# A change to a kernel

A Trainium2 kernel in Tile for eight cores. Each change is traced through the code before it is run; then its result is given, and at the end why.

## The inputs

From the reference program:

~~~python
kernel_name = 'mk_recurrent_d2_jaxref_r4_f5de78'
~~~

The reference program's inputs, by name, type and shape, before any split over the cores:

~~~text
L0_attn_x: bfloat16 [8, 512, 256]
L0_attn_w_qkv: bfloat16 [768, 256]
L0_attn_w_swiglu: bfloat16 [512, 256]
L0_attn_w_out: bfloat16 [256, 256]
L0_ffn_router_w1: bfloat16 [256, 128]
L0_ffn_router_w2: bfloat16 [128, 16]
L0_ffn_w1: bfloat16 [16, 256, 512]
L0_ffn_w2: bfloat16 [16, 256, 512]
L0_ffn_w3: bfloat16 [16, 512, 256]
L1_attn_ln_scale: bfloat16 [256]
L1_attn_ln_bias: bfloat16 [256]
L1_attn_wq: bfloat16 [256, 256]
L1_attn_wk: bfloat16 [256, 256]
L1_attn_wv: bfloat16 [256, 256]
L1_ffn_Wr: bfloat16 [256, 8]
L1_ffn_rb: bfloat16 [8]
L1_ffn_W1: bfloat16 [8, 256, 512]
L1_ffn_W2: bfloat16 [8, 512, 256]
L1_ffn_W3: bfloat16 [8, 256, 512]
L1_ffn_Ws1: bfloat16 [256, 512]
L1_ffn_Ws2: bfloat16 [512, 256]
L1_ffn_Ws3: bfloat16 [256, 512]
~~~

## The kernel

This version passes the check below. Parts that the changes do not touch are left out, as marked.

~~~python
import contextlib
import concourse.bass as bass
import concourse.tile as tile
from concourse import mybir
from concourse.libnrt import PhysicalAddress, logical_to_physical_core_id
from concourse.masks import make_identity
from concourse.replica_groups import get_dma_mask_from_physical
BF = mybir.dt.bfloat16
F32 = mybir.dt.float32
I32 = mybir.dt.int32
A = mybir.AluOpType
AF = mybir.ActivationFunctionType
AX = mybir.AxisListType
P = 128
def input_shard_spec():
    return {"L0_attn_x": (("core_a", "core_b", "hbm"), None, None)}
WHY = "counts, indices masked to 3 bits and a flag cannot leave their ranges"
class LazyWts:
    def __init__(self, lst, r):
        self.lst, self.r = lst, r
    def __getitem__(self, j):
        return self.lst[self.r][j]
def rev(ap, n):
    pat = [list(s) for s in ap.ap]
    return bass.AP(ap.tensor, ap.offset + (n - 1), [pat[0], [-1, n]])
def kernel(tc, ins, outs):
    nc = tc.nc
    V, S, T, G, SP = nc.vector, nc.scalar, nc.tensor, nc.gpsimd, nc.sync
    out = outs[0]
    ins = {k: v[:] for k, v in ins.items()}
    with tc.sbuf_pool(name="const", bufs=1) as cp, tc.sbuf_pool(name="work", bufs=1) as wp, tc.sbuf_pool(name="we", bufs=8) as wep:
        cur_pool = [wp]
        def W(shape, dt, name):
            return cur_pool[0].tile(shape, dt, name=name, tag=name)
# ... lines 35 to 40 left out
        wq_r = cp.tile([P, 6, 256], BF, name="wq_r")
        SP.dma_start(out=wq_r[:], in_=ins["L0_attn_w_qkv"].rearrange("(j p) d -> p j d", p=P))
        rw1 = cp.tile([P, 2, 128], BF, name="rw1")
        SP.dma_start(out=rw1[:], in_=ins["L0_ffn_router_w1"].rearrange("(k p) f -> p k f", p=P))
        rw2 = cp.tile([P, 32], BF, name="rw2")
        V.memset(rw2[:], 0.0)
        SP.dma_start(out=rw2[:, 0:16], in_=ins["L0_ffn_router_w2"])
        wsg_r = cp.tile([P, 4, 256], BF, name="wsg_r")
        SP.dma_start(out=wsg_r[:], in_=ins["L0_attn_w_swiglu"].rearrange("(j p) d -> p j d", p=P))
        wo_r = cp.tile([P, 2, 256], BF, name="wo_r")
        SP.dma_start(out=wo_r[:], in_=ins["L0_attn_w_out"].rearrange("(j p) d -> p j d", p=P))
        ew = []
        def load_pair(s1_, s2_, s3_):
            ts = []
            for nm, s_, pat in (("w1s", s1_, 0), ("w2s", s2_, 0), ("w3s", s3_, 1)):
                n = s_.shape[0]
                t_ = wep.tile([P, 2, 1024], BF, name=nm, tag=nm)
                if pat == 0:
                    v_ = t_[:, 0:n].rearrange("p e (k f) -> p e k f", k=2)
                else:
                    v_ = t_[:, 0:n].rearrange("p e (k f) -> p e k f", k=4)
                SP.dma_start(out=v_, in_=s_.rearrange("e (k p) f -> p e k f", p=P))
                ts.append(v_)
            return ts
# ... lines 65 to 67 left out
        wqk = cp.tile([P, 2, 2, 256], BF, name="wqk")
        SP.dma_start(out=wqk[:, 0], in_=ins["L1_attn_wq"].rearrange("(k p) e -> p k e", p=P))
        SP.dma_start(out=wqk[:, 1], in_=ins["L1_attn_wk"].rearrange("(k p) e -> p k e", p=P))
        wv = cp.tile([P, 2, 256], BF, name="wv")
        SP.dma_start(out=wv[:], in_=ins["L1_attn_wv"].rearrange("(k p) e -> p k e", p=P))
        lnT = cp.tile([P, 2, 2], BF, name="lnT")
# ... lines 74 to 76 left out
        lnTf = cp.tile([P, 2, 2], F32, name="lnTf")
        G.tensor_copy(lnTf[:], lnT[:])
        lnb = cp.tile([P, 2, 256], BF, name="lnb")
        SP.dma_start(out=lnb[:, 0], in_=ins["L1_attn_ln_scale"].partition_broadcast(P))
        SP.dma_start(out=lnb[:, 1], in_=ins["L1_attn_ln_bias"].partition_broadcast(P))
        rbb = cp.tile([P, 8], BF, name="rbb")
        SP.dma_start(out=rbb[:], in_=ins["L1_ffn_rb"].partition_broadcast(P))
        wr = cp.tile([P, 2, 8], BF, name="wr")
# ... lines 85 to 88 left out
        ident = cp.tile([P, P], BF, name="ident")
        make_identity(nc, ident[:])
        ones = cp.tile([P, P], BF, name="ones")
        V.memset(ones[:], 1.0)
        tri = cp.tile([P, P], BF, name="tri")
# ... lines 94 to 96 left out
        iota1 = cp.tile([P, 1, 64], BF, name="iota1")
        G.iota(iota1[:, 0, :], pattern=[[1, 64]], base=1, channel_multiplier=0, allow_small_or_imprecise_dtypes=True)
        S.preload_act_table_set("natural_log_exp_and_others")
        cst = cp.tile([P, 4], F32, name="cst")
        V.memset(cst[:, 0:1], 1e-6)
        V.memset(cst[:, 1:2], 1.1920929e-07)
        V.memset(cst[:, 2:3], 1.0)
        hmask = cp.tile([P, 8], F32, name="hmask")
        V.tensor_reduce(hmask[:], ident[:].rearrange("p (h d) -> p h d", d=16), AX.X, A.add)
        emask = cp.tile([P, 2], F32, name="emask")
        V.tensor_reduce(emask[:], hmask[:].rearrange("p (j t) -> p t j", t=2), AX.X, A.add)
        rev7 = cp.tile([1, 8], F32, name="rev7")
        G.iota(rev7[:], pattern=[[-1, 8]], base=7, channel_multiplier=0, allow_small_or_imprecise_dtypes=True)
        mhalf = cp.tile([P, 16], F32, name="mhalf")
        V.memset(mhalf[:], -0.5)
        V.memset(mhalf[:, 12:16], 0.125)
        def rsq(o, i):
            G.tensor_tensor(out=o, in0=i, in1=mhalf[:, 0 : i.shape[-1]], op=A.pow)
        def ln_stats(src, name):
            st = W([P, 4, 6], F32, name + "st")
            mv = W([P, 4, 2], F32, name + "mv")
            for i in range(4):
                V.bn_stats(out=st[:, i], in_=src[:, i])
                V.bn_aggr(out=mv[:, i], in_=st[:, i])
            return mv
        with tc.psum_pool(name="ps0", bufs=8) as pp, tc.sbuf_pool(name="work0", bufs=1) as wp0, tc.sbuf_pool(
            name="rot0", bufs=2
        ) as rp:
            cur_pool[0] = wp0
            def PS(shape, dt=F32):
                return pp.tile(shape, dt, name="ps", tag="ps")
            with tc.manual_schedule(engines={mybir.EngineType.Activation, mybir.EngineType.PE}):
                EPS = 1.1920929e-07
                mv = ln_stats(xt, "l0")
                vv = W([P, 8], F32, "vv")
                V.tensor_scalar(vv[:, 0:4], mv[:, :, 1], 1e-5, None, A.add)
                V.tensor_scalar(vv[:, 4:8], mv[:, :, 1], 1.0 + EPS, EPS * 1e-5, A.mult, A.add)
                rr = W([P, 8], F32, "rr")
                lrr = W([P, 8], F32, "lrr")
                S.activation(lrr[:], vv[:], AF.Ln)
                S.activation(rr[:], lrr[:], AF.Exp, scale=-0.5)
                S.preload_act_table_set("exp_and_others")
                xn = W([P, 4, 256], BF, "xn")
                for i in range(4):
                    V.tensor_scalar(xn[:, i], xt[:, i], mv[:, i, 0:1], rr[:, i : i + 1], A.subtract, A.mult)
                wqT = cp.tile([P, 2, 768], BF, name="wqT")
                wsgT = cp.tile([P, 2, 512], BF, name="wsgT")
                woT = cp.tile([P, 2, 256], BF, name="woT")
                for k in range(2):
                    t = PS([P, 6, 128], BF)
                    for j in range(6):
                        T.transpose(t[:, j], wq_r[:, j, k * 128 : k * 128 + 128], ident[:])
                    S.copy(wqT[:, k], t[:].rearrange("p j c -> p (j c)"))
                xnT = W([P, 2, 512], BF, "xnT")
                t = PS([P, 2, 4, 128], BF)
                for i in range(4):
                    for k in range(2):
# ... lines 154 to 156 left out
                for k in range(2):
                    for j in range(4):
                        T.transpose(t[:, k, j], wsg_r[:, j, k * 128 : k * 128 + 128], ident[:])
                V.tensor_copy(wsgT[:].rearrange("p k c -> p (k c)"), t[:].rearrange("p k j c -> p (k j c)"))
                hp = PS([P, 512])
                for k in range(2):
                    T.matmul(hp[:], rw1[:, k], xnT[:, k], start=k == 0, stop=k == 1)
                hth = W([P, 512], BF, "hth")
                S.activation(hth[:], hp[:], AF.Tanh, scale=0.5)
                S.preload_act_table_set("natural_log_exp_and_others")
                hs = W([P, 512], BF, "hs")
                V.scalar_tensor_tensor(hs[:], hth[:], 1.0, hp[:], A.add, A.mult)
                lg = PS([64, 256])
                def logits():
                    t = PS([P, 2, 2, 128], BF)
                    for k in range(2):
                        for j in range(2):
                            T.transpose(t[:, k, j], wo_r[:, j, k * 128 : k * 128 + 128], ident[:])
                    V.tensor_copy(woT[:].rearrange("p k c -> p (k c)"), t[:].rearrange("p k j c -> p (k j c)"))
                    for h in range(2):
                        T.matmul(lg[32 * h : 32 * h + 32], rw2[:], hs[:, h * 256 : h * 256 + 256], start=True, stop=True)
# ... lines 178 to 187 left out
                ncc = W([P, 4, 2], F32, "ncc")
                G.tensor_scalar(ncc[:, :, 0], cc[:], -1.0, None, A.mult)
                G.tensor_copy(ncc[:, :, 1], cc[:])
                G.tensor_tensor(c2[:], ncc[:], ncc[:], A.mult)
                G.tensor_scalar(c2[:], c2[:], 1.0 / 256, None, A.mult)
                junk = W([P, 256], BF, "junk")
                qks = []
                for ii in range(2):
                    vps = PS([P, 2, 256])
                    s2 = slice(2 * ii, 2 * ii + 2)
                    for h in range(2):
                        i = 2 * ii + h
                        qk = PS([P, 2, 256])
                        qks.append(qk)
                        for k in range(2):
                            T.matmul(
                                qk[:].rearrange("p a c -> p (a c)"),
                                xnT[:, k, i * 128 : i * 128 + 128],
                                wqT[:, k, 0:512],
                                start=k == 0,
                                stop=k == 1,
# ... lines 209 to 233 left out
                def cumsum(i):
                    c = PS([P, 2, 256])
                    cs.append(c)
                    for j in range(i):
                        T.matmul(c[:].rearrange("p a c -> p (a c)"), ones[:], wkv[:, j], start=j == 0, stop=False)
                    T.matmul(c[:].rearrange("p a c -> p (a c)"), tri[:], wkv[:, i], start=i == 0, stop=True)
# ... lines 240 to 269 left out
                def denom(i):
                    den = rp.tile([P, 256], F32, name="den", tag="den", bufs=4)
                    S.activation(den[:], cs[i][:, 0], AF.Ln, bias=cst[:, 0:1])
                    kvs = rp.tile([P, 256], BF, name="kvs", tag="kvs", bufs=4)
                    S.copy(kvs[:], cs[i][:, 1])
                    G.tensor_tensor(den[:], den[:], lnq[:, i], A.add)
                    dens.append((den, kvs))
                def gated(i):
                    den, kvs = dens[i]
                    y1 = rp.tile([P, 256], BF, name="y1", tag="y1")
                    S.activation(y1[:], den[:], AF.Exp, scale=-1.0)
                    G.tensor_tensor(yy[:, i], kvs[:], y1[:], A.mult)
# ... lines 282 to 312 left out
                def selh(hf):
                    for i in range(4):
                        V.tensor_tensor(
                            Sel[:, i, 8 * hf : 8 * hf + 8],
                            iota1[:].to_broadcast([P, 8, 64]),
                            posm[:, i, 8 * hf : 8 * hf + 8].unsqueeze(2).to_broadcast([P, 8, 64]),
                            A.is_equal,
                        )
# ... lines 321 to 347 left out
                ST = W([P, 8, 4, 128], BF, "ST")
                def STH(hf):
                    ts = [PS([P, 2, 4, 128], BF) for _ in range(2)]
                    for i in range(4):
                        for q in range(4):
                            T.transpose(
                                ts[q // 2][:, q % 2, i],
                                Sel[:, i, 8 * hf + 2 * q : 8 * hf + 2 * q + 2].rearrange("p e j -> p (e j)"),
                                ident[:],
                            )
                    for a in range(2):
                        V.tensor_copy(ST[:, 4 * hf + 2 * a : 4 * hf + 2 * a + 2], ts[a][:])
# ... lines 360 to 376 left out
                def GU(q):
# ... lines 378 to 392 left out
                    sg = rp.tile([P, 2, 4, 64], BF, name="sg0", tag="sg0")
                    S.activation(sg[:], g[:], AF.Silu)
                    hh = rp.tile([P, 2, 4, 64], BF, name="hh0", tag="hh0")
# ... lines 396 to 410 left out
                def CB(q):
                    for i in range(4):
                        T.matmul(
                            cmb[i // 2][:, i % 2],
                            ST[:, q, i],
                            Yw[:, q],
                            start=q == 0 and i % 2 == 0,
                            stop=q == 7 and i % 2 == 1,
                        )
# ... lines 420 to 439 left out
                for fb in range(2):
# ... lines 441 to 446 left out
                    th = rp.tile([P, 512], BF, name="th5", tag="th5")
# ... lines 448 to 474 left out
                x1 = wp.tile([P, 4, 256], F32, name="x1")
                sx = wp.tile([P, 4], F32, name="sx")
                sq = wp.tile([P, 4], F32, name="sq")
                for ii in range(2):
                    th = rp.tile([P, 2, 256], BF, name="th6", tag="th6")
                    S.activation(th[:], cmb[ii][:], AF.Silu)
                    b = rp.tile([P, 2, 256], BF, name="b6", tag="b6")
# ... lines 482 to 491 left out
                V.scalar_tensor_tensor(
                    junk3[:], x1[:, 3], 1.0, x1[:, 3], A.mult, A.mult, accum_out=sq[:, 3:4]
                )
        with tc.sbuf_pool(name="work1", bufs=1) as wp1, tc.sbuf_pool(
            name="rot1", bufs=2
        ) as rp, contextlib.ExitStack() as es:
            cur_pool[0] = wp1
            every = [wep.tile([P, 2, 1024], BF, name=nm, tag=nm) for nm in ("w1s", "w2s") * 2]
            cc_ = es.enter_context(
                tc.collective(replica_groups=[list(range(8))], shared_outs=[e[:] for e in every], sems=14)
            )
            xn1 = W([P, 4, 256], BF, "xn1")
            zn = W([P, 4, 256], BF, "zn")
            xn2 = W([P, 4, 256], BF, "xn2")
            x1T = W([P, 2, 512], BF, "x1T")
            x2T = W([P, 2, 512], BF, "x2T")
# ... lines 508 to 511 left out
            wsel = W([P, 4, 8], F32, "wsel")
            yacc = W([P, 4, 256], F32, "yacc")
            att = W([P, 4, 256], BF, "att")
            flgi = W([1, 32], I32, "flgi")
            G.memset(va[:], 1.0)
            with tc.psum_pool(name="psc", bufs=2) as pc, tc.psum_pool(name="psf", bufs=4) as pf:
                def PF(shape, dt=F32):
                    return pf.tile(shape, dt, name="pf", tag="pf")
                def expert(wts, chunks, fac, silu=False, late=0):
                    hT = rp.tile([P, 4, 512], BF, name="hT1", tag="hT1")
                    gs = {}
                    def gate(fb):
                        g = PF([P, 512])
                        for k in range(2):
                            T.matmul(g[:], wts[1][:, k, fb * 128 : fb * 128 + 128], x1T[:, k], start=k == 0, stop=k == 1)
                        th = rp.tile([P, 512], BF, name="th7", tag="th5")
                        if silu:
                            S.activation(th[:], g[:], AF.Silu)
                            a = th
                        else:
                            S.activation(th[:], g[:], AF.Tanh, scale=0.5)
                            if fb < late:
                                a = (th, g)
                            else:
                                a = rp.tile([P, 512], BF, name="a7", tag="a5")
                                V.scalar_tensor_tensor(a[:], th[:], 1.0, g[:], A.add, A.mult)
                        gs[fb] = a
                    def up(fb):
                        u = PF([P, 512])
                        for k in range(2):
                            T.matmul(u[:], wts[0][:, k, fb * 128 : fb * 128 + 128], x1T[:, k], start=k == 0, stop=k == 1)
                        if isinstance(gs[fb], tuple):
                            th, g = gs[fb]
                            gu = rp.tile([P, 512], BF, name="gu", tag="a5")
                            V.tensor_tensor(gu[:], g[:], u[:], A.mult)
                            G.scalar_tensor_tensor(hT[:, fb], th[:], 1.0, gu[:], A.add, A.mult)
                        else:
                            V.tensor_tensor(hT[:, fb], gs[fb][:], u[:], A.mult)
                    def down(i):
                        y = PF([P, 256])
                        for fb in range(4):
                            T.matmul(y[:], hT[:, fb, i * 128 : i * 128 + 128], wts[2][:, fb], start=fb == 0, stop=fb == 3)
                        if fac is None:
                            V.tensor_scalar(yacc[:, i], y[:], 0.5, None, A.mult)
                        else:
                            V.scalar_tensor_tensor(yacc[:, i], y[:], fac(i), yacc[:, i], A.mult, A.add)
                    for fb in range(4):
                        chunks.append((0.53, lambda fb=fb: gate(fb)))
                        chunks.append((0.53, lambda fb=fb: up(fb)))
                    for i in range(4):
                        chunks.append((0.53, lambda i=i: down(i)))
                def max_attention():
                    with tc.For_i(0, 16, 1) as hh:
                        qh = rp.tile([16, 2, 512], BF, name="qh", tag="qh", bufs=1)
                        for a in range(2):
                            ps = PF([16, 512])
                            for k in range(2):
                                T.matmul(
                                    ps[:], wqk[:, a, k, bass.ds(hh * 16, 16)], x2T[:, k], start=k == 0, stop=k == 1
                                )
                            V.tensor_copy(qh[:, a], ps[:])
                        for i in range(4):
                            ps = PF([P, 512])
                            T.matmul(ps[:], qh[:, 0, i * 128 : i * 128 + 128], qh[:, 1], start=True, stop=True)
                            nm = rp.tile([P, 4], F32, name="nm", tag="nm", bufs=1)
                            V.tensor_reduce(nm[:, 0:1], ps[:], AX.X, A.max)
                            V.tensor_scalar(nm[:, 1:2], nm[:, 0:1], -1.0 / 16, None, A.mult)
                            pr = rp.tile([P, 512], BF, name="pr", tag="pr", bufs=1)
                            S.activation(
                                pr[:], ps[:], AF.Exp, bias=nm[:, 1:2], scale=1.0 / 16, accum_out=nm[:, 2:3]
                            )
                            V.reciprocal(nm[:, 3:4], nm[:, 2:3])
                            t = PF([P, 4, 128], BF)
                            for kt in range(4):
                                T.transpose(t[:, kt], pr[:, kt * 128 : kt * 128 + 128], ident[:])
                            pt = rp.tile([P, 4, 128], BF, name="pt", tag="pt", bufs=1)
                            V.tensor_copy(pt[:], t[:])
                            o = PF([P, 16])
                            for kt in range(4):
                                T.matmul(
                                    o[:],
                                    pt[:, kt],
                                    va[:, kt, bass.ds(hh, 1), 0:16].rearrange("p h d -> p (h d)"),
                                    start=kt == 0,
                                    stop=kt == 3,
                                )
                            V.tensor_scalar(att[:, i, bass.ds(hh * 16, 16)], o[:], nm[:, 3:4], None, A.mult)
                mean1 = W([P, 4], F32, "mean1")
                V.tensor_scalar(mean1[:], sx[:], 1.0 / 256, None, A.mult)
                var1 = W([P, 4], F32, "var1")
                V.tensor_tensor(var1[:], mean1[:], mean1[:], A.mult)
                V.scalar_tensor_tensor(var1[:], sq[:], 1.0 / 256, var1[:], A.mult, A.subtract)
                V.tensor_scalar(var1[:], var1[:], 0.0, None, A.max)
                vv1 = W([P, 8], F32, "vv1")
                V.tensor_scalar(vv1[:, 0:4], var1[:], 1e-5, None, A.add)
                V.tensor_scalar(vv1[:, 4:8], var1[:], 1.0 + 1e-6, 1e-11, A.mult, A.add)
                rr1 = W([P, 8], F32, "rr1")
                lr1 = W([P, 8], F32, "lr1")
                with tc.manual_schedule(engines={mybir.EngineType.Activation, mybir.EngineType.PE}):
                    S.activation(lr1[:], vv1[:], AF.Ln)
                    S.activation(rr1[:], lr1[:], AF.Exp, scale=-0.5)
                    nb = W([P, 4], F32, "nb")
                    V.scalar_tensor_tensor(nb[:], mean1[:], -1.0, rr1[:, 4:8], A.mult, A.mult)
                    for i in range(4):
                        if i < 3:
                            V.tensor_scalar(
                                zn[:, i], x1[:, i], mean1[:, i : i + 1], rr1[:, 4 + i : 5 + i], A.subtract, A.mult
                            )
                        else:
                            S.activation(
                                zn[:, i], x1[:, i], AF.Identity, bias=nb[:, i : i + 1], scale=rr1[:, 4 + i : 5 + i]
                            )
                    for h in range(2):
                        tz = [PF([P, 2, 128], BF) for _ in range(2)]
                        for a in range(2):
                            for k in range(2):
                                T.transpose(tz[k][:, a], zn[:, 2 * h + a, k * 128 : k * 128 + 128], ident[:])
                        V.tensor_scalar(
                            x2T[:, 0, 256 * h : 256 * h + 256],
# ... lines 631 to 636 left out
                        S.activation(
# ... lines 638 to 640 left out
                            bias=lnTf[:, 1, 1:2],
                            scale=lnTf[:, 0, 1:2],
                        )
                    S.preload_act_table_set("exp_and_others")
                    V.tensor_scalar(xn1[:, 3], x1[:, 3], mean1[:, 3:4], rr1[:, 3:4], A.subtract, A.mult)
                    def proj(g):
                        if g:
                            pk, pq = PF([P, 512]), PF([P, 512])
                            for ps, a in ((pk, 1), (pq, 0)):
                                for k in range(2):
                                    T.matmul(
                                        ps[:], wqk[:, a, k, g * 128 : g * 128 + 128], x2T[:, k], start=k == 0, stop=k == 1
                                    )
                            V.tensor_copy(kT[:, g], pk[:])
                            for a in range(2):
                                V.tensor_scalar(qm[:, g, a], pq[:], emask[:, a : a + 1], None, A.mult)
                            return
                        hs_ = [slice(0, 256), slice(256, 512)]
                        pks, pqs = [], []
                        for h in hs_:
                            pqs.append(PF([P, 256]))
                            pks.append(PF([P, 256]))
                            for ps, a in ((pqs[-1], 0), (pks[-1], 1)):
                                for k in range(2):
                                    T.matmul(ps[:], wqk[:, a, k, 0:128], x2T[:, k, h], start=k == 0, stop=k == 1)
                            V.tensor_scalar(qm[:, 0, 0, h], pqs[-1][:], emask[:, 0:1], None, A.mult)
                            if h.start == 0:
                                V.tensor_copy(kT[:, 0, h], pks[0][:])
                        V.tensor_copy(kT[:, 0, hs_[1]], pks[1][:])
                        for h, pq in zip(hs_, pqs):
                            V.tensor_scalar(qm[:, 0, 1, h], pq[:], emask[:, 1:2], None, A.mult)
                    proj(0)
                    for i in range(3):
                        G.tensor_scalar(xn1[:, i], x1[:, i], mean1[:, i : i + 1], rr1[:, i : i + 1], A.subtract, A.mult)
                    pts = {}
                    def step(g, kt):
                        pts[g, kt] = rp.tile([P, 4, 512], BF, name="pts", tag="pts", bufs=6)
                        sc = [pc.tile([P, 2, 512], F32, name="sc", tag="sc") for _ in range(2)]
                        for h in range(4):
                            T.matmul(
                                sc[h // 2][:, h % 2],
                                kT[32 * h : 32 * h + 32, g // 2, kt * 128 : kt * 128 + 128],
                                qm[32 * h : 32 * h + 32, g // 2, g % 2],
                                start=True,
                                stop=True,
                                tile_position=(32 * h, 0),
                            )
                        for a in range(2):
                            S.activation(pts[g, kt][:, 2 * a : 2 * a + 2], sc[a][:], AF.Exp, scale=1.0 / 16)
                    def pv(g):
                        oT = PF([P, 512])
                        for kt in range(4):
                            for h in range(4):
                                T.matmul(
                                    oT[32 * h : 32 * h + 32],
                                    va[:, kt, 8 * (g // 2) + 2 * h + g % 2],
                                    pts[g, kt][:, h],
                                    start=kt == 0,
                                    stop=kt == 3,
                                    tile_position=(0, 32 * h),
                                )
                        os_ = rp.tile([P, 512], BF, name="os", tag="os")
                        V.tensor_copy(os_[:], oT[:])
                        return os_
                    def pv2(g, os_):
                        t = PF([P, 4, 4, 32], BF)
                        for i in range(4):
                            T.transpose(
                                t[:, i].rearrange("p h d -> p (h d)"), os_[:, i * 128 : i * 128 + 128], ident[:]
                            )
                        rd = rp.tile([P, 4, 4, 1], F32, name="rd", tag="rd")
                        V.reciprocal(rd[:], t[:, :, :, 16:17])
                        V.tensor_tensor(
                            att[:].rearrange("p q (b a t d) -> p q b a t d", b=2, a=4, t=2)[:, :, g // 2, :, g % 2],
                            t[:, :, :, 0:16],
                            rd[:].to_broadcast([P, 4, 4, 16]),
                            A.mult,
                        )
                    steps = [(g, kt) for g in range(4) for kt in range(4)]
                    step(*steps[0])
                    def vproj(ii):
                        ps = PF([P, 2, 16, 16])
                        for h in range(2):
                            i = 2 * ii + h
                            for k in range(2):
                                T.matmul(
                                    ps[:, h].rearrange("p h d -> p (h d)"),
                                    x2T[:, k, i * 128 : i * 128 + 128],
                                    wv[:, k],
                                    start=k == 0,
                                    stop=k == 1,
                                )
                        V.tensor_copy(va[:, 2 * ii : 2 * ii + 2, :, 0:16], ps[:])
                    tx = [PF([P, 4, 128], BF) for _ in range(2)]
                    for i in range(4):
                        for k in range(2):
                            T.transpose(tx[k][:, i], xn1[:, i, k * 128 : k * 128 + 128], ident[:])
                    for k in range(2):
                        V.tensor_copy(x1T[:, k], tx[k][:].rearrange("p i c -> p (i c)"))
# ... lines 740 to 746 left out
                    raw = W([P, 4, 8], F32, "raw")
                    V.tensor_scalar(raw[:], lp[:], 1.0 / 16, None, A.mult)
                    V.tensor_tensor(sel[:], raw[:], rbb[:].unsqueeze(1).to_broadcast([P, 4, 8]), A.add)
                    v8 = W([P, 4, 8], F32, "v8")
# ... lines 751 to 757 left out
                    def extremes():
                        tt = lambda o, a, b, op: G.tensor_tensor(o, a, b, op)
                        for a in range(2):
                            x, y = ext
                            if a:
                                tt(x[:], kT[:], kT[:], A.mult)
                            else:
                                tt(y[:], qm[:, :, 0], qm[:, :, 1], A.add)
                                tt(x[:], y[:], y[:], A.mult)
                            for n in (256, 128):
                                tt(y[:, :, 0:n], x[:, :, 0:n], x[:, :, n : 2 * n], A.add)
                                tt(x[:, :, 0:n], y[:, :, 0:n], y[:, :, 0:n], A.mult)
                            tt(x[:, :, 0:64], x[:, :, 0:64], x[:, :, 64:128], A.add)
                            tt(fin[:, 2 * a : 2 * a + 2], x[:, :, 0:32], x[:, :, 32:64], A.add)
                        for n in (16, 8, 4, 2, 1):
                            tt(fin[:, :, 0:n], fin[:, :, 0:n], fin[:, :, n : 2 * n], A.add)
                        tt(pw[:], fin[:, :, 0], mhalf[:, 12:16], A.pow)
                        tt(pw[:, 2:4], pw[:, 0:2], pw[:, 2:4], A.mult)
                    def guard():
                        qkm = pw[:, 2:4]
                        bnd = PF([1, 2, 8])
                        for g in range(2):
                            T.matmul(bnd[:, g], qkm[:, g : g + 1], hmask[:], start=True, stop=True)
                        bm = W([1, 2], F32, "bm")
                        V.tensor_reduce(bm[:, 0:1], bnd[:].rearrange("p g h -> p (g h)"), AX.X, A.max)
                        V.tensor_scalar(bm[:, 0:1], bm[:, 0:1], 60.0 * 16, -1.0, A.is_le, A.mult)
                        V.tensor_scalar(bm[:, 1:2], bm[:, 0:1], 1.0, None, A.add)
                        V.tensor_copy(flgi[:, 16:17], bm[:, 1:2])
                        V.scalar_tensor_tensor(
                            bm[:, 0:1], bm[:, 1:2], 1024.0, R["key8"][:, 2:3], A.mult, A.max
                        )
                        V.tensor_scalar(bm[:, 1:2], R["key8"][:, 4:5], 7.5, 1024.0, A.is_gt, A.mult)
                        V.tensor_tensor(bm[:, 0:1], bm[:, 0:1], bm[:, 1:2], A.max)
                        V.tensor_copy(flgi[:, 17:18], bm[:, 0:1])
                    rk = []
                    pos1 = W([P, 4, 8], F32, "pos1")
                    pr = W([P, 4, 2], F32, "pr")
                    Sl = W([P, 4, 2, 64], BF, "Sl")
                    Slw = W([P, 4, 2, 64], BF, "Slw")
                    SlT = W([P, 4, 128], BF, "SlT")
                    xg = W([P, 2, 128], BF, "xg")
                    def pick(rs):
                        for r in rs:
                            V.tensor_scalar(
                                wsel[:, :, r : r + 1],
                                w8[:, :, bass.ds(R["idx"][r], 1)],
                                1.0 if r < 4 else 2.0,
                                None,
                                A.mult,
                            )
                    def slots():
                        for a in range(2):
                            V.tensor_copy(pr[:, :, a : a + 1], pos1[:, :, bass.ds(R["idx"][2 + a], 1)])
                        V.tensor_tensor(
                            Sl[:],
                            iota1[:].unsqueeze(1).to_broadcast([P, 4, 2, 64]),
                            pr[:].unsqueeze(3).to_broadcast([P, 4, 2, 64]),
                            A.is_equal,
                        )
                        G.tensor_tensor(Slw[:], Sl[:], wsel[:, :, 2:4].unsqueeze(3).to_broadcast([P, 4, 2, 64]), A.mult)
                    def gather():
                        g = PF([P, 2, 128])
                        for k in range(2):
                            for i in range(4):
                                T.matmul(
                                    g[:, k],
                                    xn1[:, i, k * 128 : k * 128 + 128],
                                    Sl[:, i].rearrange("p a c -> p (a c)"),
                                    start=i == 0,
# ... lines 827 to 833 left out
                    C = {}
                    def cup(which):
                        u = PF([P, 4, 2, 64])
                        for a in range(2):
                            for fb in range(4):
                                for k in range(2):
                                    T.matmul(
                                        u[:, fb, a],
                                        rk[2 + a][which][:, k, fb * 128 : fb * 128 + 128],
                                        xg[:, k, 64 * a : 64 * a + 64],
                                        start=k == 0,
                                        stop=k == 1,
                                    )
                        if which:
                            th = rp.tile([P, 4, 2, 64], BF, name="th7", tag="th5")
                            S.activation(th[:], u[:], AF.Tanh, scale=0.5)
                            C["a"] = rp.tile([P, 4, 2, 64], BF, name="a7", tag="a5")
                            V.scalar_tensor_tensor(C["a"][:], th[:], 1.0, u[:], A.add, A.mult)
                        else:
                            C["h"] = W([P, 4, 2, 64], BF, "ch")
                            V.tensor_tensor(C["h"][:], C["a"][:], u[:], A.mult)
                    def cdown():
                        y = PF([P, 256])
                        for fb in range(4):
# ... lines 858 to 866 left out
                        V.tensor_copy(C["y"][:], y[:])
                    def scatter(ii):
                        o = PF([P, 2, 256])
                        for h in range(2):
                            T.matmul(o[:, h], SlT[:, 2 * ii + h], C["y"][:], start=True, stop=True)
                        sl = slice(2 * ii, 2 * ii + 2)
                        V.tensor_tensor(yacc[:, sl], o[:], yacc[:, sl], A.add)
                    R = {}
                    def load_experts(es_):
                        ts = [wep.tile([P, 2, 1024], BF, name=nm, tag=nm) for nm in ("w1s", "w2s", "w3s")]
                        res = []
                        for a, e in enumerate(es_):
# ... lines 879 to 886 left out
                            res.append(vs_)
                        return res
                    def routing():
                        cnt = PF([1, 32])
                        posp = PF([P, 4, 8])
                        T.matmul(cnt[:], ones[:, 0:1], mk1[:].rearrange("p i e -> p (i e)"), start=True, stop=True)
                        for i in range(4):
                            for j in range(i + 1):
                                T.matmul(
                                    posp[:, i], (tri if j == i else ones)[:], mk1[:, j], start=j == 0, stop=j == i
                                )
                        V.tensor_tensor(pos1[:], posp[:], mk1[:], A.mult)
# ... lines 899 to 911 left out
                    def weights():
# ... lines 913 to 918 left out
                        p8 = W([P, 4, 8], F32, "p8")
                        S.activation(p8[:], tt[:], AF.Exp)
                        sm1 = W([P, 4], F32, "sm1")
                        V.tensor_reduce(sm1[:], p8[:], AX.X, A.add)
                        V.reciprocal(sm1[:], sm1[:])
                        V.tensor_scalar(sm1[:], sm1[:], 0.5, None, A.mult)
                        V.tensor_tensor(w8[:], p8[:], sm1[:].unsqueeze(2).to_broadcast([P, 4, 8]), A.mult)
                        pick(range(4))
                        slots()
                    ex = [[], [], []]
                    expert([w_[:, 0] for w_ in sw], ex[0], None)
                    for r in range(2):
                        expert(LazyWts(rk, r), ex[r + 1], lambda i, r=r: wsel[:, i, r : r + 1])
                    fills = ex[0][:8] + ex[1][:2] + ex[0][8:] + ex[1][2:8]
                    fills += [(0.7, gather)] + ex[2][:4] + [(0.53, lambda: cup(1)), (0.53, lambda: cup(0))]
                    fills += ex[2][4:8] + ex[1][8:] + [(0.6, cdown)] + ex[2][8:10] + [(0.27, lambda: scatter(0))]
                    fills += ex[2][10:] + [(0.27, lambda: scatter(1))]
                    fills.insert(1, (0.2, routing))
                    fills.insert(5, (0.1, weights))
                    fills.insert(9, (1.06, lambda: proj(1)))
                    osd = {}
                    total = sum(c for c, _ in fills) + 3 * 1.5
                    for i in range(4):
                        G.tensor_tensor(xn2[:, i], zn[:, i], lnb[:, 0], A.mult)
                        G.tensor_tensor(xn2[:, i], xn2[:, i], lnb[:, 1], A.add)
                    spent, done = 0.0, 0
                    vproj(1)
                    for n, s_ in enumerate(steps):
                        if n < 2:
                            continue
                        step(*s_)
                        if n == 15:
                            guard()
                        g, kt = s_
                        if g > 0 and kt == 1:
                            osd[g - 1] = pv(g - 1)
                            spent += 1.2
                        if g > 0 and kt == 2:
                            pv2(g - 1, osd[g - 1])
                            spent += 0.3
                        while done < len(fills) and (n == 15 or spent + fills[done][0] / 2 < total * (n - 1) / 13.5):
                            fills[done][1]()
                            spent += fills[done][0]
                            done += 1
                        if n == 5:
                            extremes()
                    pv2(3, pv(3))
                    S.preload_act_table_set("silu_and_others")
                    _, keys = nc.values_load_multi_w_load_instructions(
                        flgi[:, 0:8], min_val=0, max_val=8191, skip_runtime_bounds_check_because=WHY
                    )
                    _, flags = nc.values_load_multi_w_load_instructions(
                        flgi[:, 16:18], min_val=0, max_val=8191, skip_runtime_bounds_check_because=WHY
                    )
                s1 = W([P, 4, 256], BF, "zn")
                def residual():
                    for ii in range(2):
                        sl = slice(2 * ii, 2 * ii + 2)
                        V.tensor_tensor(s1[:, sl], att[:, sl], xn2[:, sl], A.add)
                residual()
                def run_expert(wts, fac):
                    fl = []
                    expert(wts, fl, fac, silu=True)
                    for _, f in fl:
                        f()
                def overflow(r):
                    ov = rp.tile([P, 4], F32, name="ov", tag="ov")
                    V.tensor_scalar(ov[:], pr[:, :, r - 2], 64.0, 2.0, A.is_gt, A.mult)
                    V.tensor_tensor(wsel[:, :, r], wsel[:, :, r], ov[:], A.mult)
                    run_expert(rk[r], lambda i: wsel[:, i, r : r + 1])
                with tc.If(flags[1] > 8 * 64 + 7):
                    with tc.If(keys[2] > 8 * 64 + 7):
                        overflow(2)
                        with tc.If(keys[3] > 8 * 64 + 7):
                            overflow(3)
                    with tc.If(keys[4] > 7):
                        pick(range(4, 8))
                        for r in (4, 6):
                            for a, wts in enumerate(load_experts(R["idx"][r : r + 2])):
                                run_expert(wts, lambda i, r=r + a: wsel[:, i, r : r + 1])
                    with tc.If(flags[0] > 0):
                        max_attention()
                        residual()
                        S.preload_act_table_set("silu_and_others")
            mine = W([P, 4, 256], BF, "xn1")
            for ii in range(2):
                sl = slice(2 * ii, 2 * ii + 2)
                th = rp.tile([P, 2, 256], BF, name="th8", tag="th6")
                S.activation(th[:], yacc[:, sl], AF.Silu)
                b = rp.tile([P, 2, 256], BF, name="b8", tag="b6")
                V.tensor_tensor(b[:], th[:], s1[:, sl], A.mult)
                V.tensor_tensor(mine[:, sl], b[:], x1[:, sl], A.add)
            slot = lambda r, ii: every[r // 2][:, r % 2, 512 * ii : 512 * ii + 512]
            def store(r, ii, ap):
                (S if r % 2 else SP).dma_start(
                    out=out[r, 256 * ii : 256 * ii + 256].rearrange("(i p) d -> p i d", p=P),
                    in_=ap.rearrange("p (i d) -> p i d", i=2),
                )
            mine_f = [mine[:, 2 * ii : 2 * ii + 2].rearrange("p i d -> p (i d)") for ii in range(2)]
            for arm in tc.SwitchCoreId(
                [mybir.EngineType.Pool, mybir.EngineType.SP, mybir.EngineType.Activation], n=512
            ):
                r = arm.logical % 8
                phys = lambda k: logical_to_physical_core_id(arm.logical - r + k, arm.node_id_4)
                if r:
                    pa = PhysicalAddress.from_phys(phys(0), node_id=arm.node_id_4)
                    for ii in range(2):
# ... lines 1026 to 1032 left out
                        )
                else:
                    cc_.wait_entry_barrier(synchronizes=[e[:] for e in every])
                    for ii in range(2):
# ... lines 1037 to 1042 left out
~~~

## The check

Each version is built for the chip and then run in the instruction-level simulator with its race detector on. The run must end, and the outputs must be finite and agree with the reference within bounds. A version can fail by a data race, a semaphore race, a deadlock, NaN or inf, wrong values, a read of memory that it has not written, or a refusal by the build. The simulator fills memory that was never written with NaN and refuses most reads of bytes that still belong to an earlier tile. Tile gives a tile its slot at its first write; tiles of one tag take their slots in the order in which the code first writes them, while other ready work may be reordered; a deadlock over slots is found when the kernel is built.

## Change 1, to the kernel above

~~~diff
--- before.py
+++ after.py
@@ -139,9 +139,9 @@
                 xn = W([P, 4, 256], BF, "xn")
                 for i in range(4):
                     V.tensor_scalar(xn[:, i], xt[:, i], mv[:, i, 0:1], rr[:, i : i + 1], A.subtract, A.mult)
-                wqT = cp.tile([P, 2, 768], BF, name="wqT")
-                wsgT = cp.tile([P, 2, 512], BF, name="wsgT")
-                woT = cp.tile([P, 2, 256], BF, name="woT")
+                wqT = W([P, 2, 768], BF, "wqT")
+                wsgT = W([P, 2, 512], BF, "wsgT")
+                woT = W([P, 2, 256], BF, "woT")
                 for k in range(2):
                     t = PS([P, 6, 128], BF)
                     for j in range(6):
@@ -552,7 +552,7 @@
                         for fb in range(4):
                             T.matmul(y[:], hT[:, fb, i * 128 : i * 128 + 128], wts[2][:, fb], start=fb == 0, stop=fb == 3)
                         if fac is None:
-                            V.tensor_scalar(yacc[:, i], y[:], 0.5, None, A.mult)
+                            V.tensor_scalar(yacc[:, i], y[:], 0.25, None, A.mult)
                         else:
                             V.scalar_tensor_tensor(yacc[:, i], y[:], fac(i), yacc[:, i], A.mult, A.add)
                     for fb in range(4):
@@ -576,7 +576,7 @@
                             nm = rp.tile([P, 4], F32, name="nm", tag="nm", bufs=1)
                             V.tensor_reduce(nm[:, 0:1], ps[:], AX.X, A.max)
                             V.tensor_scalar(nm[:, 1:2], nm[:, 0:1], -1.0 / 16, None, A.mult)
-                            pr = rp.tile([P, 512], BF, name="pr", tag="pr", bufs=1)
+                            pr = rp.tile([P, 512], BF, name="pr", tag="th5")
                             S.activation(
                                 pr[:], ps[:], AF.Exp, bias=nm[:, 1:2], scale=1.0 / 16, accum_out=nm[:, 2:3]
                             )
@@ -584,7 +584,7 @@
                             t = PF([P, 4, 128], BF)
                             for kt in range(4):
                                 T.transpose(t[:, kt], pr[:, kt * 128 : kt * 128 + 128], ident[:])
-                            pt = rp.tile([P, 4, 128], BF, name="pt", tag="pt", bufs=1)
+                            pt = rp.tile([P, 4, 128], BF, name="pt", tag="a5")
                             V.tensor_copy(pt[:], t[:])
                             o = PF([P, 16])
                             for kt in range(4):
@@ -702,6 +702,8 @@
                         os_ = rp.tile([P, 512], BF, name="os", tag="os")
                         V.tensor_copy(os_[:], oT[:])
                         return os_
+                    def gcols(t, g):
+                        return t[:].rearrange("p q (b a t d) -> p q b a t d", b=2, a=4, t=2)[:, :, g // 2, :, g % 2]
                     def pv2(g, os_):
                         t = PF([P, 4, 4, 32], BF)
                         for i in range(4):
@@ -711,11 +713,13 @@
                         rd = rp.tile([P, 4, 4, 1], F32, name="rd", tag="rd")
                         V.reciprocal(rd[:], t[:, :, :, 16:17])
                         V.tensor_tensor(
-                            att[:].rearrange("p q (b a t d) -> p q b a t d", b=2, a=4, t=2)[:, :, g // 2, :, g % 2],
+                            gcols(att, g),
                             t[:, :, :, 0:16],
                             rd[:].to_broadcast([P, 4, 4, 16]),
                             A.mult,
                         )
+                        if g < 3:
+                            G.tensor_tensor(gcols(s1, g), gcols(att, g), gcols(xn2, g), A.add)
                     steps = [(g, kt) for g in range(4) for kt in range(4)]
                     step(*steps[0])
                     def vproj(ii):
@@ -801,7 +805,7 @@
                             V.tensor_scalar(
                                 wsel[:, :, r : r + 1],
                                 w8[:, :, bass.ds(R["idx"][r], 1)],
-                                1.0 if r < 4 else 2.0,
+                                0.5 if r < 4 else 1.0,
                                 None,
                                 A.mult,
                             )
@@ -925,14 +929,34 @@
                         V.tensor_tensor(w8[:], p8[:], sm1[:].unsqueeze(2).to_broadcast([P, 4, 8]), A.mult)
                         pick(range(4))
                         slots()
+                    s1 = W([P, 4, 256], BF, "s1")
+                    sb = W([P, 4, 256], BF, "sb")
+                    c3 = W([P, 4, 4, 16], F32, "c3")
+                    mine = W([P, 4, 256], BF, "mine")
+                    def prep(ii):
+                        sl = slice(2 * ii, 2 * ii + 2)
+                        th = rp.tile([P, 2, 256], BF, name="th8", tag="th6")
+                        S.activation(th[:], yacc[:, sl], AF.Tanh)
+                        V.scalar_tensor_tensor(sb[:, sl], th[:], 1.0, yacc[:, sl], A.add, A.mult)
+                    def merge(ii):
+                        sl = slice(2 * ii, 2 * ii + 2)
+                        b = rp.tile([P, 2, 256], BF, name="b8", tag="b6")
+                        V.tensor_tensor(b[:], sb[:, sl], s1[:, sl], A.mult)
+                        V.tensor_tensor(mine[:, sl], b[:], x1[:, sl], A.add)
+                        V.tensor_tensor(
+                            c3[:, sl],
+                            b[:].rearrange("p q (b a t d) -> p q b a t d", b=2, a=4, t=2)[:, :, 1, :, 1],
+                            gcols(x1, 3)[:, sl],
+                            A.add,
+                        )
                     ex = [[], [], []]
                     expert([w_[:, 0] for w_ in sw], ex[0], None)
                     for r in range(2):
                         expert(LazyWts(rk, r), ex[r + 1], lambda i, r=r: wsel[:, i, r : r + 1])
                     fills = ex[0][:8] + ex[1][:2] + ex[0][8:] + ex[1][2:8]
                     fills += [(0.7, gather)] + ex[2][:4] + [(0.53, lambda: cup(1)), (0.53, lambda: cup(0))]
-                    fills += ex[2][4:8] + ex[1][8:] + [(0.6, cdown)] + ex[2][8:10] + [(0.27, lambda: scatter(0))]
-                    fills += ex[2][10:] + [(0.27, lambda: scatter(1))]
+                    fills += ex[2][4:8] + ex[1][8:] + [(0.6, cdown)] + ex[2][8:10] + [(0.27, lambda: scatter(0)), (0.0, lambda: prep(0))]
+                    fills += ex[2][10:] + [(0.27, lambda: scatter(1)), (0.0, lambda: prep(1))]
                     fills.insert(1, (0.2, routing))
                     fills.insert(5, (0.1, weights))
                     fills.insert(9, (1.06, lambda: proj(1)))
@@ -942,12 +966,13 @@
                         G.tensor_tensor(xn2[:, i], zn[:, i], lnb[:, 0], A.mult)
                         G.tensor_tensor(xn2[:, i], xn2[:, i], lnb[:, 1], A.add)
                     spent, done = 0.0, 0
+                    G.tensor_copy(gcols(s1, 3), gcols(xn2, 3))
                     vproj(1)
                     for n, s_ in enumerate(steps):
                         if n < 2:
                             continue
                         step(*s_)
-                        if n == 15:
+                        if n == 13:
                             guard()
                         g, kt = s_
                         if g > 0 and kt == 1:
@@ -956,26 +981,24 @@
                         if g > 0 and kt == 2:
                             pv2(g - 1, osd[g - 1])
                             spent += 0.3
-                        while done < len(fills) and (n == 15 or spent + fills[done][0] / 2 < total * (n - 1) / 13.5):
+                        while done < len(fills) and (n == 15 or spent + fills[done][0] / 2 < total * (n - 1) / 12.5):
                             fills[done][1]()
                             spent += fills[done][0]
                             done += 1
                         if n == 5:
                             extremes()
+                    for ii in range(2):
+                        merge(ii)
                     pv2(3, pv(3))
-                    S.preload_act_table_set("silu_and_others")
+                    m3 = W([P, 4, 4, 16], BF, "m3")
+                    V.tensor_tensor(m3[:], gcols(att, 3), gcols(sb, 3), A.mult)
+                    V.tensor_tensor(gcols(mine, 3), m3[:], c3[:], A.add)
                     _, keys = nc.values_load_multi_w_load_instructions(
                         flgi[:, 0:8], min_val=0, max_val=8191, skip_runtime_bounds_check_because=WHY
                     )
                     _, flags = nc.values_load_multi_w_load_instructions(
                         flgi[:, 16:18], min_val=0, max_val=8191, skip_runtime_bounds_check_because=WHY
                     )
-                s1 = W([P, 4, 256], BF, "zn")
-                def residual():
-                    for ii in range(2):
-                        sl = slice(2 * ii, 2 * ii + 2)
-                        V.tensor_tensor(s1[:, sl], att[:, sl], xn2[:, sl], A.add)
-                residual()
                 def run_expert(wts, fac):
                     fl = []
                     expert(wts, fl, fac, silu=True)
@@ -987,6 +1010,7 @@
                     V.tensor_tensor(wsel[:, :, r], wsel[:, :, r], ov[:], A.mult)
                     run_expert(rk[r], lambda i: wsel[:, i, r : r + 1])
                 with tc.If(flags[1] > 8 * 64 + 7):
+                    S.preload_act_table_set("silu_and_others")
                     with tc.If(keys[2] > 8 * 64 + 7):
                         overflow(2)
                         with tc.If(keys[3] > 8 * 64 + 7):
@@ -998,16 +1022,15 @@
                                 run_expert(wts, lambda i, r=r + a: wsel[:, i, r : r + 1])
                     with tc.If(flags[0] > 0):
                         max_attention()
-                        residual()
                         S.preload_act_table_set("silu_and_others")
-            mine = W([P, 4, 256], BF, "xn1")
-            for ii in range(2):
-                sl = slice(2 * ii, 2 * ii + 2)
-                th = rp.tile([P, 2, 256], BF, name="th8", tag="th6")
-                S.activation(th[:], yacc[:, sl], AF.Silu)
-                b = rp.tile([P, 2, 256], BF, name="b8", tag="b6")
-                V.tensor_tensor(b[:], th[:], s1[:, sl], A.mult)
-                V.tensor_tensor(mine[:, sl], b[:], x1[:, sl], A.add)
+                    for ii in range(2):
+                        sl = slice(2 * ii, 2 * ii + 2)
+                        V.tensor_tensor(s1[:, sl], att[:, sl], xn2[:, sl], A.add)
+                        th = rp.tile([P, 2, 256], BF, name="th8", tag="th6")
+                        S.activation(th[:], yacc[:, sl], AF.Silu, scale=2.0)
+                        b = rp.tile([P, 2, 256], BF, name="b8", tag="b6")
+                        V.tensor_tensor(b[:], th[:], s1[:, sl], A.mult)
+                        V.tensor_tensor(mine[:, sl], b[:], x1[:, sl], A.add)
             slot = lambda r, ii: every[r // 2][:, r % 2, 512 * ii : 512 * ii + 512]
             def store(r, ii, ap):
                 (S if r % 2 else SP).dma_start(
~~~

### Trace

1. Hunks in order.
 - `wqT`, `wsgT`, `woT` move from `cp` to `W`, which is `wp0` there; shapes are unchanged.
 - Shared-expert `down` takes 0.25 for 0.5. `pick` takes 0.5/1.0 for 1.0/2.0.
 - `max_attention`: `pr` goes to tag `th5` and `pt` to tag `a5`, without `bufs=1`.
 - `gcols` is new; `pv2` gains a GpSimd add into `s1` for g < 3.
 - New tiles `s1`, `sb`, `c3`, `mine`; new functions `prep` and `merge`; two zero-cost fills.
 - `G.tensor_copy` fills `s1` group 3. `guard` moves from n=15 to n=13, and the divisor from 13.5 to 12.5.
 - After the loop: `merge`, `pv2(3, ...)`, `m3`, the patch of `mine`. The silu preload, the residual and the final merge move into the outer `If`.

2. Weight tiles. Does anything read `wqT`, `wsgT` or `woT` after `wp0` closes? The printed reads are in layer 0: `wqT[:, k, 0:512]` and the transposes' copies. Layer 1 prints `wqk`, `wv` and expert weights only. `cur_pool[0] = wp0` is set before the calls, and the writes keep their names. The remaining uses sit in left-out layer 0 lines.

3. Space. `cp` loses 3072 + 2048 + 1024 = 6144 bytes per partition and `wp0` gains the same, so layer 0 is level. In layer 1 `work1` gains `s1` 2048, `sb` 2048, `c3` 4·4·16·4 = 1024, `mine` 2048 and `m3` 512, or 7680. `rot1` loses the `pr` and `pt` tags, 2048. Net is 7680 − 2048 − 6144 = −512. `th5` and `a5` already hold 512 bf16 elements, and `th6`/`b6` already existed there. No growth.

4. Scaling. Is every contribution to `yacc` halved exactly once?
 - Shared expert: 0.5 becomes 0.25.
 - Experts 0 and 1 use `wsel[:, i, r : r + 1]`, halved by `pick`.
 - Capacity experts 2 and 3 carry `wsel` through `Slw`; `cdown` is partly left out, but `scatter` adds its result with no constant of its own.
 - `overflow` multiplies `wsel` by 2.0, a ratio, so it stays half. Experts 4–7 use 1.0 for 2.0.
 With z = 2·yacc, silu(z) = z·(1 + tanh(z/2))/2 = yacc·(1 + tanh(yacc)). `prep` computes exactly `(th + 1.0) * yacc`. In the `If`, `AF.Silu, scale=2.0` gives the same value. The numbers agree.

5. Is `yacc` complete when `prep` runs? The list reads `ex[1][8:]`, `cdown`, `ex[2][8:10]`, `scatter(0)`, `prep(0)`. Entries 8 and 9 of an expert are `down(0)` and `down(1)`; `ex[0][8:]` came earlier. So rows 0:2 are complete. `ex[2][10:]` and `scatter(1)` then precede `prep(1)`. The three inserts, at 1, 5 and 9, shift the list without reordering these. The data dependence orders Tanh after V's writes.

6. Loop timing. Costs are 3·12·0.53 = 19.08, plus gather 0.7, cup 1.06, cdown 0.6, scatter 0.54, routing 0.2, weights 0.1 and proj 1.06: 23.34. With 4.5 added, `total` is 27.84. One n is worth 2.23 instead of 2.06. Does `proj(1)` still precede `extremes` at n=5 and `step` with g=2 at n=8? Before index 9 come seven chunks of 0.53 and 0.3, 4.01 in all. At n=3, 4.01 + 0.53 = 4.54 is not below 4.45; at n=4 it is below 6.68. So it runs at n=4, in time. At n=15 the `n == 15` clause empties the list, so both `prep` calls are issued before `merge`.

7. `guard` at n=13. It reads `pw`, written by `extremes` after n=5, and `R["key8"]`. `routing` is fill 1, which runs at n=2; its lines are partly left out, and the old order gave the key no other visible producer. Can PE, in manual order, stick? `bnd` needs a `pf` slot and `pw`. GpSimd's `extremes` needs `kT` and `qm`, ready since n=4. The new GpSimd add for g=2 comes from `pv2(2)` at n=14, later than `guard` in program order, and ready work need not be placed behind it. No cycle follows. `bnd` is released by `V.tensor_reduce`.

8. `s1` before its readers. `pv2(0)`, `pv2(1)`, `pv2(2)` run at n=6, 10 and 14, writing groups 0, 1, 2. Group 3 gets `xn2` before the loop, after the xn2 writes. `s1` is defined before the loop, so the closures find it. `merge` reads all of `s1` after the loop: every byte has a writer. All GpSimd operands are SBUF (`att`, `xn2`, `s1`), so the missing PSUM access is not met. The Trainium skill, in "GPSIMD Engine Reference", warns that consecutive Pool instructions are no barrier across cores; here each core rereads only its own 16 partitions, and Tile makes the semaphores.

9. Shapes. `gcols` gives [P, 4, 4, 16] with steps 256, 32, 1: three free dimensions, as many as a 3-D operand takes and as the unchanged `att` destination has. `gcols(x1, 3)[:, sl]`, the slice of `b` and `c3[:, sl]` are each [P, 2, 4, 16]. Dim 0 stays the partition. Inputs of each new Vector op begin at partition 0, so the different-quadrant hazard is absent.

10. Group 3 arithmetic. `merge` leaves c3 = sb·xn2 + x1. Then `m3` = att·sb and mine = m3 + c3, which is sb·(att + xn2) + x1. The whole-tile write of `mine` overlaps the later patch, but it is a tracked write after write on one tile, both on V. `c3` is fully written for ii = 0 and 1. Does bf16 rounding of `m3` or `b` matter? The old `b` and `mine` were bf16 too.

11. Activation tables. The main path now has Exp and Tanh. The Trainium skill, "ScalarE: Activation LUTs", puts tanh in `exp_and_others`, which was preloaded before these steps. In layer 1 Silu survives only inside the outer `If`, whose first line preloads its set; the flag-0 branch preloads again after Exp. The final Silu depends on `yacc`, and inner `If`s are discrete units.

12. The `If` tail. `s1`, `th8`, `b8` and `mine` are rebuilt after any `max_attention`, from live `att` and `xn2`. When the branch is not taken, `mine` already holds the result. `th6` and `b6` tiles from `prep` and `merge` have had their last reads by then.

13. `max_attention` tags. One trip writes four `pr` and four `pt`, alternating over two slots each. The third `pr` needs the first's transposes done; the third `pt` needs the first's matmuls done. Neither waits on a later tile. Outside `th7`/`a7` tiles have been consumed before. The local `pr` does not shadow the outer one that `overflow` reads.

14. Removed reuse: `s1` no longer takes `zn`, nor `mine` `xn1`, which only lengthens separation. `pts` keeps six slots: n=0..5 fill them, and `pv(0)` is issued at n=5 before step 6.

15. Forecast: no fault followed from a printed line. The riskiest new access is `merge` reading `s1` written piecewise by GpSimd; `G.tensor_copy(gcols(s1, 3), gcols(xn2, 3))` with the three `pv2` adds closes it. Residual doubt lies in the early `guard` and in left-out tag names. The version should pass.

Verdict before the run: it passes the check (chance of passing: 83 in 100).

### Result

The version passed the check.

## Why change 1 passed

A near version read memory that it had not written, or went out of bounds:

~~~text
concourse.bass_interp.WorkerFailure: Worker process crashed during simulation: 1 (exit code 1), 2 (exit code 1), 3 (exit code 1), 4 (exit code 1), 5 (exit code 1), 6 (exit code 1), 7 (exit code 1), 8 (exit code 1)
Worker 1 raised RuntimeError: Attempt to read data for sbuf tensor s1_1249 (id: 178) accessed memory that's potentially conflicting with
- xeT_493 (line 34, id: 105)
(The other workers' errors are in this exception's `raised`, and on stderr.)
~~~

From that version to this one:

~~~diff
--- before.py
+++ after.py
@@ -939,4 +939,6 @@
                         S.activation(th[:], yacc[:, sl], AF.Tanh)
                         V.scalar_tensor_tensor(sb[:, sl], th[:], 1.0, yacc[:, sl], A.add, A.mult)
+                    def merge(ii):
+                        sl = slice(2 * ii, 2 * ii + 2)
                         b = rp.tile([P, 2, 256], BF, name="b8", tag="b6")
                         V.tensor_tensor(b[:], sb[:, sl], s1[:, sl], A.mult)
@@ -986,4 +988,6 @@
                         if n == 5:
                             extremes()
+                    for ii in range(2):
+                        merge(ii)
                     pv2(3, pv(3))
                     m3 = W([P, 4, 4, 16], BF, "m3")
~~~

The riskiest access is the read of `s1[:, sl]`, because `s1` is filled in four parts: group 3 by `G.tensor_copy(gcols(s1, 3), gcols(xn2, 3))` before the loop, and groups 0, 1 and 2 by `pv2` at n=6, 10 and 14. The fills run on their own cost schedule. Before `prep(0)` the fills have spent 22.01, and the attention charges through n=13 add 4.2. That makes 26.21, below 27.84·12/12.5 = 26.73, so `prep(0)` is issued at n=13, one step before group 2 of `s1` is written.

In the passing version `prep` reads only `yacc`, complete for its rows by then. The reads of `s1` sit in `merge`, called after the loop.

The near version had no `def merge(ii):`, so `V.tensor_tensor(b[:], sb[:, sl], s1[:, sl], A.mult)` belonged to `prep`. At n=13 it read group 2 with no writer before it in program order. The message names `s1_1249` and bytes still conflicting with `xeT_493`, an earlier tile; group 2 is the only part of `s1` in that read without an earlier writer, since groups 0, 1 and 3 were written by n=10. Deciding rule, from the code and the checker's message: in an engine's read such as this one, of a tile that the core fills itself, every byte that is read needs a writer earlier in the program, since a read is not made to wait for a later write.

The trace in hindsight. The forecast was right. Step 8 decided it: `pv2` writes at n=6, 10 and 14, and `merge` reads all of `s1` after the loop. It did not compute that `prep(0)` falls at n=13, which is why the split matters.

Step 6 is false in "At n=15 the `n == 15` clause empties the list". At n=14 the limit is 27.84·13/12.5 = 28.95 and the last spent value is 27.84, so the list is already empty at n=14. Step 2 is false in counting the transposes' copies among the reads: `S.copy(wqT[:, k], ...)` and the `V.tensor_copy` lines write `wqT`, `wsgT` and `woT`, so the only printed read is `wqT[:, k, 0:512]`; its conclusion is unaffected.

Steps 2 and 7 rested partly on left-out lines (`R["key8"]` in step 7). The pass settles the early `guard`, the build's space and the weight-tile move for the simulator; a chip was not run.

To carry over. When a consumer moves into a cost-scheduled fill list, compute the loop trip at which it is issued and check that every part of each tile it reads has been written by an earlier trip or earlier in the same trip.
